# A change to a kernel

A Trainium2 kernel in Tile. Each change is traced through the code before it is run; then its result is given, and at the end why.

## The inputs

From the reference program:

~~~python
kernel_name = 'mk_metaformer_d4_conv_nchw128_50a030'
~~~

The reference program's inputs, by name, type and shape:

~~~text
x: float32 [4, 128, 64, 64]
L0_conv_w_reduce: float32 [32, 128]
L0_conv_b_reduce: float32 [32]
L0_conv_w_span: float32 [392, 32]
L0_conv_b_span: float32 [392]
L0_ffn_W: float32 [128, 128]
L0_ffn_V: float32 [128, 128]
L0_ffn_gamma: float32 [128]
L0_ffn_beta: float32 [128]
L1_conv_w_off: float32 [18, 128, 3, 3]
L1_conv_b_off: float32 [18]
L1_conv_w_mod: float32 [9, 128, 3, 3]
L1_conv_b_mod: float32 [9]
L1_conv_weight: float32 [128, 128, 3, 3]
L1_conv_bias: float32 [128]
L1_ffn_gate_w: float32 [64, 128]
L1_ffn_gate_b: float32 [64]
L1_ffn_weight1: float32 [64, 129, 512]
L1_ffn_weight2: float32 [64, 513, 128]
L2_conv_reweight: float32 [124, 128, 3, 3]
L2_conv_conv_w: float32 [4, 128, 3, 3]
L2_ffn_gate_w: float32 [64, 128]
L2_ffn_gate_b: float32 [64]
L2_ffn_weight1: float32 [64, 129, 512]
L2_ffn_weight2: float32 [64, 513, 128]
L3_conv_w_qkv: float32 [384, 128]
L3_conv_w_out: float32 [128, 128]
L3_conv_b_out: float32 [128]
L3_ffn_router_w: float32 [128, 8]
L3_ffn_router_b: float32 [8]
L3_ffn_expert_w: float32 [8, 128, 128]
L3_ffn_expert_b: float32 [8, 128]
~~~

## The kernel

This version passes the check below. Parts that the changes do not touch are left out, as marked.

~~~python
from contextlib import ExitStack
from functools import partial
import concourse.bass as bass
import concourse.tile as tile
from concourse import mybir
from concourse.masks import make_identity
from concourse._compat import with_exitstack
F32 = mybir.dt.float32
BF16 = mybir.dt.bfloat16
I32 = mybir.dt.int32
U32 = mybir.dt.uint32
AF = mybir.ActivationFunctionType
# ... lines 13 to 17 left out
P = 128
B, H, W = 4, 64, 64
N = H * W
CH = 512
NCH = N // CH
ROWS = CH // W
NT = N // P
class Net:
# ... lines 26 to 41 left out
    def row_of_ones(self, n, j):
        return self.ident[0:n, j : j + 1].to_broadcast([n, P])
    def chunk(self, b, c):
        return self.xs[:, b, c * CH : (c + 1) * CH]
    def layernorm(self, batches, eps, dst, sb, ps, banks=2, deep=1):
        self.centred(batches, eps, dst, sb, ps, banks, deep)()
    def centred(self, batches, eps, dst, sb, ps, banks=2, deep=1):
# ... lines 49 to 53 left out
        for j, (b, c) in enumerate(todo):
# ... lines 55 to 58 left out
            sq = sb.tile([P, CH], F32, name="ln_sq", tag="ln_sq", bufs=4)
            nc.scalar.activation(sq, pd, AF.Square)
            squares.append(sq)
# ... lines 62 to 74 left out
        def scaled():
            for j, (b, c) in enumerate(todo):
                rows = slice(32 * (j % 4), 32 * (j % 4) + 32)
                own = 32 * (j % 4) + j // 4
                pb = ps.tile([P, CH], F32, name="ln_r", tag="pd", bufs=banks)
                nc.tensor.matmul(
                    pb,
                    self.ident[rows, own : own + 1].to_broadcast([32, P]),
# ... lines 83 to 87 left out
                nc.vector.tensor_mul(d, d, as_shape(pb, d))
        return scaled
    def normed(self, b, eps, dst, sb, bank):
# ... lines 91 to 102 left out
        for c in range(NCH):
# ... lines 104 to 107 left out
            sq = sb.tile([P, CH], F32, name="ln_sq", tag="ln_sq", bufs=6)
            nc.scalar.activation(as_shape(sq, d), d, AF.Square)
            squares.append(sq)
# ... lines 111 to 118 left out
        for c in range(NCH):
            rows = slice(32 * (c % 4), 32 * (c % 4) + 32)
            own = 32 * (c % 4) + c // 4
            pb = bank()
            nc.tensor.matmul(
                pb, self.ident[rows, own : own + 1].to_broadcast([32, P]), rstd[rows], start=True, stop=True
            )
            d = dst(c)
            nc.vector.tensor_mul(d, d, as_shape(pb, d))
            if c % 2:
                yield
    def normed_groups(self, n, eps, sb, bank, scaled, by_scalar):
        nc = self.nc
        PN = n * NCH
        ds, rstds = {}, {}
        def stat(p, j, pv, squares):
# ... lines 135 to 137 left out
            if by_scalar[p]:
                nc.scalar.copy(d, pd)
            else:
                nc.vector.tensor_copy(d, pd)
            sq = sb.tile([P, CH], F32, name="ln_sq", tag="ln_sq", bufs=6)
            nc.scalar.activation(sq, pd, AF.Square)
            squares.append(sq)
# ... lines 145 to 154 left out
        def scale(p, r):
            pbs = []
            for q in range(4):
                rows = slice(32 * q, 32 * q + 32)
                own = 32 * q + r
                pb = bank("pb")
                nc.tensor.matmul(
                    pb, self.ident[rows, own : own + 1].to_broadcast([32, P]), rstds[p][rows], start=True, stop=True
                )
                pbs.append(pb)
            for q, pb in enumerate(pbs):
                j = 4 * r + q
                scaled(n * p + j // NCH, j % NCH, ds.pop((p, j)), pb)
        for p in range(B // n):
# ... lines 169 to 179 left out
            rstds[p] = rstd
# ... lines 181 to 186 left out
def padded_pair(net, pool, pad, name, n=2):
    side = H + 2 * pad
    out = []
    for i in range(n):
# ... lines 191 to 193 left out
        out.append(t)
    return out
def involution(net):
    tc, nc, ins = net.tc, net.nc, net.ins
    K, DIL, PAD, CR = 7, 2, 6, 32
# ... lines 199 to 205 left out
    with ExitStack() as ctx:
        dram = ctx.enter_context(tc.tile_pool(name="inv_dram", bufs=1, space=bass.MemoryType.DRAM))
        image = dram.tile([B, P, SIDE * SIDE + EXTRA], F32, name="inv_image")
        reds = dram.tile([B, NCH // 4, P, CH], F32, name="inv_reds")
        held = ctx.enter_context(tc.tile_pool(name="inv_in", bufs=2))
# ... lines 211 to 216 left out
        def reading(band, seen, red):
# ... lines 218 to 220 left out
            for k in range(TAPS):
                rows = slice(k * CR, (k + 1) * CR)
# ... lines 223 to 233 left out
        with tc.tile_pool(name="inv_a", bufs=2) as sb, tc.tile_pool(name="inv_a_ps", bufs=2, space=PSUM) as ps:
# ... lines 235 to 249 left out
            for m in range(TAPS * 2):
                nc.sync.dma_start(
                    bias[m * 16 : (m + 1) * 16].rearrange("p u n -> p (u n)"),
                    ins["L0_conv_b_span"][m : m + 1, :].to_broadcast([16, UNITS * BLOCKS]),
                )
            def bank(tag="pd"):
                return ps.tile([P, CH], F32, name=f"inv_{tag}", tag=tag, bufs={"pd": 2, "pv": 1, "pb": 4, "pr": 1}[tag])
            def inside(b, c):
                row = rows[(b * NCH + c) % len(rows)]
                return row, row[:, :, PAD : PAD + W]
# ... lines 260 to 268 left out
            def scaled(b, c, d, pb):
# ... lines 270 to 273 left out
                row, to = inside(b, c)
                nc.vector.tensor_mul(to, as_shape(d, to), as_shape(pb, to))
                first = (PAD + c * ROWS) * SIDE
                nc.sync.dma_start(
                    image[b, :, first : first + ROWS * SIDE], row.rearrange("p r x -> p (r x)")
                )
            loaded.append(band_tiles())
            first_band = reading(0, *loaded[0])
            with tc.manual_schedule(engines=ORDERED):
# ... lines 283 to 285 left out
                loaded.append(load(1))
        sb = ctx.enter_context(tc.tile_pool(name="inv", bufs=2))
        ps = ctx.enter_context(tc.tile_pool(name="inv_ps", bufs=1, space=PSUM))
        wspan = wspan.rearrange("p (i f n m) -> p i f n m", i=K, f=2, n=BLOCKS)
        wtap = [sb.tile([P, K, BLOCKS, 2 * t, 16], F32, name=f"wtap{t}", bufs=1) for t in (4, 3)]
        for half, eng in enumerate((nc.vector, nc.gpsimd)):
            m = 2 * (TAPS - half)
            for blk in range(BLOCKS):
                eng.tensor_copy(
                    wtap[half][:, :, blk], wspan[:, :, half, blk, 0:m].unsqueeze(3).to_broadcast([P, K, m, 16])
# ... lines 296 to 301 left out
        def make(unit, seen, red, n):
# ... lines 303 to 306 left out
            for blk in pair:
                prods.append(sb.tile([P, 2, CH], F32, name="inv_prod", tag="inv_prod", bufs=10))
            for h in range(2):
                for blk, prod in zip(pair, prods):
                    pk = ps.tile([P, CH], F32, name="inv_pk", tag="pk", bufs=6)
                    rg = slice(CR * (2 * (blk % 2) + h), CR * (2 * (blk % 2) + h) + CR)
# ... lines 313 to 320 left out
                    by = bias[0:m, unit, blk : blk + 1]
                    if blk == 1 or (blk == 3 and h == 0):
                        nc.scalar.activation(prod[0:m, h], pk[0:m], AF.Identity, bias=by)
                        nc.gpsimd.tensor_mul(of, view, of)
                    else:
                        nc.vector.scalar_tensor_tensor(
                            out=of, in0=as_shape(pk[0:m], of), scalar=by, in1=view, op0=ALU.add, op1=ALU.mult
# ... lines 328 to 341 left out
        with tc.manual_schedule(engines=ORDERED):
            late = []
            for band in range(B * H // BAND):
# ... lines 345 to 355 left out
                if band + 2 < B * H // BAND:
                    loaded.append(load(band + 2))
            for work in late:
                add(*work)
def recurrence(net, beside):
# ... lines 361 to 365 left out
    with ExitStack() as ctx:
        sb = ctx.enter_context(tc.tile_pool(name="rnn", bufs=1))
# ... lines 368 to 392 left out
        def scaled(b, c, d, pb):
            to = xn[:, :, b, c * PART : (c + 1) * PART].rearrange("p t s -> p s t")
            nc.vector.tensor_mul(to, as_shape(d, to), as_shape(pb, to))
        with (
            tc.tile_pool(name="rnn_a", bufs=1) as sa,
            tc.tile_pool(name="rnn_a_ps", bufs=1, space=PSUM) as pa,
            tc.manual_schedule(engines=ORDERED),
        ):
            def bank(tag="pd"):
                return pa.tile([P, CH], F32, name=f"rnn_{tag}", tag=tag, bufs={"pd": 3, "pv": 1, "pb": 4}[tag])
            pt = bank("pb")
# ... lines 404 to 407 left out
            pt = bank("pb")
# ... lines 409 to 429 left out
        ps = ctx.enter_context(tc.tile_pool(name="rnn_ps", bufs=2, space=PSUM))
# ... lines 431 to 471 left out
class Sampling:
    HATS, PICKED = (3, 4), 7
    def __init__(self, net, one, dram):
# ... lines 475 to 477 left out
        self.kept = [dram.tile([NCH, P, CH], F32, name=f"dcn_kept{b}") for b in range(B)]
        self.all_idx = [dram.tile([NCH, P, 4 * KK], I32, name=f"dcn_all_idx{b}") for b in range(B)]
        self.all_w = [dram.tile([NCH, P, 16 * KK], F32, name=f"dcn_all_w{b}") for b in range(B)]
        self.tables = [dram.tile([SIDE * SIDE + 1, 2, P], F32, name=f"dcn_table{b}") for b in range(B)]
# ... lines 482 to 497 left out
        for axis in range(2):
            grid = one.tile([P, NT, KK], I32, name="dcn_grid", tag="dcn_grid")
            for half in range(2):
                p = slice(64 * half, 64 * half + 64)
# ... lines 502 to 508 left out
            self.grids.append(t)
# ... lines 510 to 516 left out
        for k in range(len(self.HATS)):
            j = k * self.PICKED
            nc.vector.tensor_copy(self.cols[:, k, :], picks[:, j : j + 1].to_broadcast([P, P]))
            for p in range(3):
                two = picks[:, j + 1 + 2 * p : j + 3 + 2 * p].unsqueeze(2).to_broadcast([P, 2, P // 2])
# ... lines 522 to 526 left out
        for half in range(2):
            p = slice(64 * half, 64 * half + 64)
# ... lines 529 to 546 left out
def recurrence_and_deformable(net):
    with ExitStack() as ctx:
        dram = ctx.enter_context(net.tc.tile_pool(name="dcn_dram", bufs=1, space=bass.MemoryType.DRAM))
        one = ctx.enter_context(net.tc.tile_pool(name="dcn_early", bufs=1))
        deformable(net, recurrence(net, lambda: Sampling(net, one, dram)))
def deformable(net, sampling):
# ... lines 553 to 560 left out
    BANKS = {"pt": 2, "out": 1, "pd": 1, "pv": 1, "by": 2}
# ... lines 562 to 564 left out
    with ExitStack() as ctx:
        one = ctx.enter_context(tc.tile_pool(name="dcn", bufs=1))
        sb = ctx.enter_context(tc.tile_pool(name="dcn_s", bufs=2))
        ps = ctx.enter_context(tc.tile_pool(name="dcn_ps", bufs=2, space=PSUM))
# ... lines 569 to 573 left out
        for i in range(2):
            t = one.tile([P, CH], BF16, name=f"dcn_rowt{i}", bufs=1)
            nc.gpsimd.memset(t, 0.0)
            rowts.append(t)
# ... lines 578 to 582 left out
        def plan(b):
            def bank(tag="pd" if b else "pt"):
                return ps.tile([P, CH], F32, name=f"dcn_{tag}", tag=tag, bufs=BANKS[tag])
            def inside(c):
                return xp[:, PAD + c * ROWS : PAD + (c + 1) * ROWS, PAD : PAD + W]
            half, rstds = range(NCH // 2), []
            def centred(c, squares):
# ... lines 590 to 595 left out
                sq = sb.tile([P, CH], F32, name="ln_sq", tag="ln_sq", bufs=4)
                nc.scalar.activation(as_shape(sq, d), d, AF.Square)
                squares.append(sq)
            def deviations(squares):
# ... lines 600 to 607 left out
                rstds.append(rstd)
                yield
            def inverted(h):
                for i in range(4):
                    part = rstds[h][:, i * P : (i + 1) * P]
# ... lines 613 to 615 left out
                for i in range(4):
                    nc.tensor.transpose(pt[:, i * P : (i + 1) * P], rstds[h][:, i * P : (i + 1) * P], net.ident)
# ... lines 618 to 623 left out
            def scaled(c):
                rows = slice(32 * (c % 4), 32 * (c % 4) + 32)
                pb = bank()
                nc.tensor.matmul(
                    pb,
                    net.ident[rows, rows.start : rows.start + 1].to_broadcast([32, P]),
                    rstds[c // 4][rows],
# ... lines 631 to 635 left out
                nc.vector.tensor_mul(d, d, as_shape(pb, d))
                yield
            xts = []
            def turned(c):
# ... lines 640 to 642 left out
                else:
                    nc.scalar.copy(xt[:, 0, :], xts[-1][:, ROWS, :])
                xts.append(xt)
                for r0 in range(0, ROWS, 4):
# ... lines 647 to 651 left out
                    nc.scalar.copy(xt[:, r0 + 1 : r0 + 5, :], pt)
# ... lines 653 to 730 left out
        def places(b, off):
            frac, row = [], new("row")
# ... lines 733 to 735 left out
            at = slice(H0, H0 + NH)
            for axis in range(2):
                pos, low, lowi, over = new("pos"), new("low"), new("lowi", I32), new("over")
                frac.append(new(f"frac{axis}"))
# ... lines 740 to 761 left out
                if axis == 0:
                    nc.vector.tensor_scalar(row, low, float(SIDE), float(SIDE + 1), op0=ALU.mult, op1=ALU.add)
                else:
                    nc.vector.tensor_add(row, row, low)
                yield
            idx = new("idx", I32)
            nc.vector.tensor_copy(idx, row)
# ... lines 769 to 776 left out
            nc.vector.tensor_tensor(
                rows_of, apart.to_broadcast(shape), sampling.steps[:, :, :, 1:].to_broadcast(shape), ALU.add
# ... lines 779 to 782 left out
            nc.vector.tensor_mul(rows_of, rows_of, mask[:, :, at].unsqueeze(3).to_broadcast(shape))
# ... lines 784 to 811 left out
        def taken(rows, idx, c, k, i):
# ... lines 813 to 821 left out
            by = near_w[:, c % 2, i : i + 2, k, :].unsqueeze(3).to_broadcast([P, 2, 4, P])
            nc.vector.tensor_mul(near, near, by)
# ... lines 824 to 839 left out
        def fold(b, tile, turned):
            pf = ps.tile([P, CH], F32, name="dcn_pf", tag="by", bufs=BANKS["by"])
# ... lines 842 to 846 left out
        def hats(b, c, po, pieces, turned):
            def picked(which):
                by = ps.tile([P, CH], F32, name="dcn_by", tag="by", bufs=BANKS["by"])
                nc.tensor.matmul(by, which, rowt, start=True, stop=True)
                return by
            def across(k):
                by = picked(sampling.cols[:, k, :])
                hx = hxs[k] = sb.tile([P, CH], F32, name="dcn_hx", tag="dcn_hx", bufs=NH)
                nc.scalar.activation(hx, by, AF.Abs, bias=sampling.steps[:, 0, 0, 0:1])
            def bent(k):
                nc.scalar.activation(hxs[k], hxs[k], AF.Relu, bias=sampling.ones, scale=-1.0)
            def weighted(k, p):
                by = bys.pop(0)
                sq = sqs[k, p] = sb.tile([P, CH], F32, name="dcn_square", tag="dcn_square", bufs=4)
                nc.vector.tensor_mul(sq, hxs[k], by)
            def sampled(k, p):
                sq = sqs.pop((k, p))
                for i in range(Q4):
                    tile = Q4 * c + i - 1 + p
                    if 0 <= tile < NT:
                        cols = slice(i * P, (i + 1) * P)
                        nc.tensor.matmul(
                            po[0][:, cols], folded[tile][:, k * P : (k + 1) * P], sq[:, cols], start=False, stop=False,
# ... lines 870 to 872 left out
            pr = ps.tile([P, CH], BF16, name="dcn_pr", tag="by", bufs=BANKS["by"])
# ... lines 874 to 879 left out
            nc.scalar.copy(rowt[0:n], pr[0:n])
# ... lines 881 to 887 left out
            bys.append(picked(sampling.lines[:, 0, 0, :]))
            yield
            for m, (k, p) in enumerate(todo):
                weighted(k, p)
                if m + 1 < len(todo):
                    k1, p1 = todo[m + 1]
                    bys.append(picked(sampling.lines[:, k1, p1, :]))
# ... lines 895 to 906 left out
        with tc.manual_schedule(engines=ORDERED):
# ... lines 908 to 916 left out
            def at(lag, do, *args):
                later.setdefault(n + lag, []).append(partial(do, *args))
            def turn_back(k, pt, po, b, c):
                st = sb.tile([P, CH], F32, name="dcn_st", tag="st")
                nc.scalar.copy(st, pt[0])
# ... lines 922 to 944 left out
            for b in range(B):
# ... lines 946 to 955 left out
                for c in range(NCH):
                    nc.vector.tensor_copy(near_w[:, c % 2], w[:, Q4 * c : Q4 * c + Q4])
                    po = {}
                    busy.append(hats(b, c, po, pieces, turned))
# ... lines 960 to 982 left out
def deformable_in_full(net, sampling):
    tc, nc = net.tc, net.nc
    KK, Q4 = 9, 4
    with (
        tc.tile_pool(name="dfull", bufs=2) as sb,
        tc.tile_pool(name="dfull_ps", bufs=2, space=PSUM) as ps,
    ):
        for b in range(B):
            table = sampling.squares(sampling.tables[b])
            with tc.For_i(0, NCH, 1) as c:
                idx = sb.tile([P, Q4, KK], I32, name="dfull_idx", tag="idx")
                w = sb.tile([P, Q4, KK, 4], F32, name="dfull_w", tag="w")
                x = sb.tile([P, CH], F32, name="dfull_x", tag="x")
                nc.sync.dma_start(
                    idx.rearrange("p t k -> p (t k)"),
                    sampling.all_idx[b][bass.ds(c, 1)].rearrange("o p j -> (o p) j"),
                )
                nc.sync.dma_start(
                    w.rearrange("p t k q -> p (t k q)"),
                    sampling.all_w[b][bass.ds(c, 1)].rearrange("o p j -> (o p) j"),
                )
                nc.sync.dma_start(x, sampling.kept[b][bass.ds(c, 1)].rearrange("o p t -> (o p) t"))
                po = ps.tile([P, CH], F32, name="dfull_out", tag="out")
                for k in range(KK):
                    pt = ps.tile([P, CH], F32, name="dfull_pt", tag="pt")
                    for i in range(Q4):
                        g = sb.tile([P, 4, P], F32, name="dfull_g", tag="g")
                        nc.gpsimd.indirect_dma_start(
                            out=g.rearrange("p q c -> p (q c)"),
                            out_offset=None,
                            in_=table,
                            in_offset=bass.IndirectOffsetOnAxis(ap=idx[:, i, k : k + 1], axis=0),
                        )
                        nc.vector.tensor_mul(g, g, w[:, i, k, :].unsqueeze(2).to_broadcast([P, 4, P]))
                        for q in range(4):
                            nc.tensor.matmul(
                                pt[:, i * P : (i + 1) * P],
                                g[:, q, :],
                                net.ident,
                                start=q == 0,
                                stop=q == 3,
                            )
                    st = sb.tile([P, CH], F32, name="dfull_st", tag="st")
                    nc.scalar.copy(st, pt)
                    nc.tensor.matmul(po, sampling.wk[:, k, :], st, start=k == 0, stop=k == KK - 1)
                nc.vector.scalar_tensor_tensor(
                    out=x, in0=po, scalar=sampling.bias, in1=x, op0=ALU.add, op1=ALU.add
                )
                nc.sync.dma_start(sampling.kept[b][bass.ds(c, 1)].rearrange("o p t -> (o p) t"), x)
            nc.sync.dma_start(as_chunks(net.xs[:, b, :]), sampling.kept[b].rearrange("c p t -> p c t"))
def expert_choice(net, layer):
    tc, nc, ins = net.tc, net.nc, net.ins
    E, D, HID = 64, P, 512
    NH = HID // P
    EG = 4
    GROUPS = E // EG
    CG = P // EG
    PAIRS = B // 2
    K, ROW = 8, P + 16
    EARLY, LATE = 4, 1
    GONE = -3.0e38
    w1, w2 = ins[f"L{layer}_ffn_weight1"], ins[f"L{layer}_ffn_weight2"]
# ... lines 1045 to 1050 stand in the diff
        nc.sync.dma_start(gate, ins[f"L{layer}_ffn_gate_w"])
        gbias = keep.tile([P, 1], F32, name="moe_gbias")
        b2 = keep.tile([P, D], F32, name="moe_b2")
        for i in range(2):
            nc.sync.dma_start(gbias[i * E : (i + 1) * E], ins[f"L{layer}_ffn_gate_b"])
            nc.sync.dma_start(b2[i * E : (i + 1) * E], w2[:, HID, :])
        b1 = keep.tile([E, HID], F32, name="moe_b1")
        nc.sync.dma_start(b1, w1[:, D, :])
        b1t = keep.tile([P, NH, E], F32, name="moe_b1t")
        pooled = keep.tile([P, E, B], F32, name="moe_pooled")
        FROM = E - EG
        back = keep.tile([P, PAIRS, FROM + P], F32, name="moe_back")
        nc.gpsimd.memset(back, 0.0)
        for b in range(B):
            at = FROM + E * (b % 2)
            nc.gpsimd.tensor_copy(back[:, b // 2, at : at + EG], net.ident[:, b:P:CG])
        chosen = [keep.tile([P, N], F32, name=f"moe_chosen{i}") for i in range(PAIRS)]
        totals = [keep.tile([P, 1], F32, name=f"moe_total{i}") for i in range(PAIRS)]
        cgate = keep.tile([D, E], F32, name="moe_cgate")
        behind = keep.tile([P, 1], F32, name="moe_behind")
        nc.gpsimd.memset(behind[0:E], 0.0)
        nc.gpsimd.memset(behind[E:P], float(N))
        tops = {}
        negs = [keep.tile([P, 1], F32, name=f"moe_neg{p}") for p in range(PAIRS)]
        def mark(p):
            lg = chosen[p]
            nc.vector.match_replace(out=lg, in_to_replace=tops[p], in_values=lg, imm_value=GONE)
        def choose(p, exps):
            lg = chosen[p]
            nc.vector.scalar_tensor_tensor(
                out=lg, in0=lg, scalar=GONE, in1=exps, op0=ALU.is_equal, op1=ALU.mult
            )
        def load(g):
            wp = early if g % (EARLY + LATE) < EARLY else late
            e0 = g * EG
            t1 = wp.tile([D, EG, HID], F32, name="moe_w1", tag="w1")
            nc.sync.dma_start(t1, w1[e0 : e0 + EG, 0:D, :].rearrange("e d h -> d e h"))
            t2 = wp.tile([P, EG, NH * D], F32, name="moe_w2", tag="w2")
            nc.sync.dma_start(t2, w2[e0 : e0 + EG, 0:HID, :].rearrange("e (p i) o -> p e (i o)", i=NH))
            return t1, t2
        weights = [load(g) for g in range(EARLY)]
        with (
            tc.tile_pool(name="moe_a", bufs=2) as sb,
            tc.tile_pool(name="moe_a_ps", bufs=3, space=PSUM) as ps,
            tc.manual_schedule(engines=ORDERED),
        ):
            def bank(tag, name):
                return ps.tile([P, CH], F32, name=f"moe_{name}", tag=tag, bufs={"a": 3, "b": 3}.get(tag, 1))
            stats = {}
            def stat(p, j):
                if j == 0:
                    stats[p] = (bank("pv", "pv"), [])
# ... lines 1103 to 1109 stand in the diff
                    variances(p, j // 4 - 1)
            def variances(p, r):
                pv, squares = stats[p]
                for q in range(4):
                    nc.tensor.matmul(
                        pv[32 * q : 32 * q + 32],
                        net.ewin[:, 31 - r : 63 - r],
                        squares[4 * r + q],
                        start=r == 0,
                        stop=r == 3,
                    )
            rstds, turned = {}, {}
            def scales(p):
                variances(p, 3)
                rstd = sb.tile([P, CH], F32, name="moe_rstd", tag="moe_rstd")
                nc.scalar.activation(rstd, stats[p][0], AF.Sqrt, bias=net.eps[1e-5])
                rstds[p] = rstd
            def inverted(p):
                nc.vector.reciprocal(rstds[p], rstds[p])
            def turn_scales(p):
                pt = bank("a", "pr")
                for k in range(4):
                    nc.tensor.transpose(pt[:, k * P : (k + 1) * P], rstds[p][:, k * P : (k + 1) * P], net.ident)
                turned[p] = sb.tile([P, 2, NCH, 4], F32, name="moe_turned", tag="moe_turned")
                nc.vector.tensor_copy(
# ... lines 1135 to 1154 stand in the diff
            for q in range(4):
                group = slice(32 * q, 32 * q + 32)
                for r in range(2):
                    for i in range(2):
                        at = 32 * q + 2 * i + r
                        nc.gpsimd.tensor_copy(
                            own[group, r, i * E : (i + 1) * E], net.ident[group, at : at + 1].to_broadcast([32, E])
                        )
            def rows(b, c):
                p, i = divmod(b, 2)
                pt = bank("b", "pt")
                for t in range(4):
                    tok = slice((4 * c + t) * P, (4 * c + t + 1) * P)
                    nc.tensor.transpose(pt[:, t * P : (t + 1) * P], net.xs[:, b, tok], net.ident)
                xt = xts[(b * NCH + c) % len(xts)]
                nc.scalar.copy(xt[:, :, 0:P], pt.rearrange("p (t d) -> p t d", d=P))
                nc.scalar.copy(xt[:, :, P], turned[p][:, i, c, :])
                first = i * N + c * CH
                nc.sync.dma_start(tables[p][first : first + CH, :].rearrange("(t p) r -> p t r", p=P), xt)
            places, shares, asked = {}, {}, {}
            def largest(p):
                top = keep.tile([P, K], F32, name=f"moe_top{p}")
                nc.vector.max(out=top, in_=chosen[p])
                tops[p] = top
                place = sb.tile([P, K], U32, name="moe_place", tag="moe_place")
                nc.vector.max_index(out=place, in_max=top, in_values=chosen[p])
                row = sb.tile([P, K], F32, name="moe_row", tag="moe_row")
                nc.vector.tensor_copy(row, place)
                nc.vector.tensor_scalar(row, row, behind, None, op0=ALU.add)
                places[p] = sb.tile([P, K], I32, name="moe_idx", tag="moe_idx")
                nc.vector.tensor_copy(places[p], row)
# ... lines 1186 to 1192 stand in the diff
                shares[p] = sb.tile([P, K], F32, name="moe_share", tag="moe_share")
                nc.scalar.activation(shares[p], tops[p], AF.Exp, bias=negs[p])
                nc.vector.tensor_reduce(totals[p], sums[p], AX.X, ALU.add)
            def ask(p, j):
                if j == 0:
                    asked[p] = sb.tile([P, K, ROW], F32, name="moe_asked", tag="moe_asked")
                nc.gpsimd.indirect_dma_start(
                    out=asked[p][:, j, :],
                    out_offset=None,
                    in_=tables[p],
                    in_offset=bass.IndirectOffsetOnAxis(ap=places[p][:, j : j + 1], axis=0),
                )
            def pool(p):
                nc.vector.reciprocal(totals[p], totals[p])
                nc.vector.tensor_scalar_mul(shares[p], shares[p], totals[p])
                acc = bank("acc", "acc")[:, 0 : 2 * E]
                for j in range(K):
                    diag = sb.tile([P, P], F32, name="moe_diag", tag="moe_diag", bufs=4)
                    nc.vector.tensor_scalar(
                        diag,
                        net.ident,
                        shares[p][:, j : j + 1],
                        asked[p][:, j, P : P + 1],
                        op0=ALU.mult,
                        op1=ALU.mult,
                    )
                    nc.tensor.matmul(acc, asked[p][:, j, 0:P], diag, start=j == 0, stop=j == K - 1)
                raw = sb.tile([P, 2 * E], F32, name="moe_raw", tag="moe_raw")
                nc.scalar.copy(raw, acc)
                pc = bank("a", "pc")[:, 0 : 2 * E]
                nc.tensor.matmul(pc, net.cent, raw, start=True, stop=True)
                nc.vector.tensor_copy(
                    pooled[:, :, 2 * p : 2 * p + 2], pc.rearrange("p (i e) -> p e i", e=E)
                )
            for j in range(2 * NCH):
# ... lines 1228 to 1234 stand in the diff
            nc.tensor.matmul(pg[:, 0:E], net.cent, gate, start=True, stop=True)
            nc.vector.tensor_copy(cgate, pg[:, 0:E])
# ... lines 1237 to 1258 stand in the diff
                rows(3, c)
                ask(0, c)
            for c in range(NCH):
                exponentials(1, c)
            denominators(1)
            for j in range(K):
                ask(1, j)
            pool(0)
            pg = bank("b", "pb").rearrange("p (i c) -> p i c", i=NH)
            for i in range(NH):
                nc.tensor.transpose(pg[:, i, 0:E], b1[:, i:HID:NH], net.ident[0:E, 0:E])
            nc.vector.tensor_copy(b1t, pg[:, :, 0:E])
            pool(1)
        ob = ctx.enter_context(tc.tile_pool(name="moe_out", bufs=1))
        ots = [ob.tile([P, D], F32, name=f"moe_ot{i}") for i in range(PAIRS)]
        with (
            tc.tile_pool(name="moe_b", bufs=2) as sb,
            tc.tile_pool(name="moe_b_ps", bufs=2, space=PSUM) as ps,
            tc.tile_pool(name="moe_w_b", bufs=LATE) as late,
            tc.manual_schedule(engines=ORDERED),
        ):
            def first(g):
                e0 = g * EG
                t1, t2 = weights.pop(0) if weights else load(g)
                ph = phs[g % 2]
                for j in range(EG):
                    nc.tensor.matmul(
                        ph[j * CG : j * CG + B], pooled[:, e0 + j, :], t1[:, j, :], start=True, stop=True
                    )
                hs = sb.tile([P, HID], F32, name="moe_hs", tag="hs")
                nc.scalar.copy(hs, ph)
                return hs, t2
            def turn(g, hs):
                e0 = g * EG
                pt = ps.tile([P, NH, EG, CG], F32, name="moe_pt2", tag="pt2")
                for i in range(NH):
                    nc.tensor.transpose(pt[:, i].rearrange("p j k -> p (j k)"), hs[:, i:HID:NH], net.ident)
                act = sb.tile([P, NH, EG, B], F32, name="moe_act", tag="act", bufs=3)
                nc.vector.tensor_add(
                    act,
                    pt[:, :, :, 0:B],
                    b1t[:, :, e0 : e0 + EG].unsqueeze(3).to_broadcast([P, NH, EG, B]),
                )
                nc.scalar.activation(act, act, AF.Gelu)
                return act
            def second(g, act, t2):
                po = pos[g % 2]
                for i in range(NH):
                    for j in range(EG):
                        nc.tensor.matmul(
# ... lines 1309 to 1352 left out
        with tc.tile_pool(name="moe_c_ps", bufs=8, space=PSUM) as ps:
            for p in range(PAIRS):
                for c in range(NCH):
                    for i in range(2):
                        py = ps.tile([P, CH], F32, name="moe_py", tag="py")
                        part = slice(i * E, (i + 1) * E)
# ... lines 1359 to 1363 left out
def convolution(net):
# ... lines 1365 to 1370 left out
    with (
        tc.tile_pool(name="conv_dram", bufs=1, space=bass.MemoryType.DRAM) as dram,
        tc.tile_pool(name="conv", bufs=2) as sb,
        tc.tile_pool(name="conv_ps", bufs=2, space=PSUM) as ps,
    ):
        spread = [dram.tile([NCH, CH], F32, name=f"conv_spread{b}") for b in range(B)]
# ... lines 1377 to 1382 left out
        for t in terms:
            for row in (0, SIDE - 1):
                nc.gpsimd.memset(t[:, :, row, :], 0.0)
# ... lines 1386 to 1398 left out
        def bank(tag="pd"):
            return ps.tile([P, CH], F32, name=f"conv_{tag}", tag=tag, bufs={"pd": 4, "po": 3, "pv": 1}[tag])
        def clipped(b):
# ... lines 1402 to 1415 left out
            for c in range(NCH):
# ... lines 1417 to 1420 left out
                sq = sb.tile([P, CH], F32, name="ln_sq", tag="ln_sq", bufs=6)
                nc.scalar.activation(sq, pd, AF.Square)
                squares.append(sq)
# ... lines 1424 to 1436 left out
            if b:
                for r in range(2):
                    nc.sync.dma_start(spread[b][4 * r : 4 * r + 4, :], rstd[r:P:32])
                ways = []
                def way(c):
                    by = sb.tile([P, CH], F32, name="conv_by", tag="conv_by", bufs=4)
                    nc.sync.dma_start(by, spread[b][c : c + 1, :].to_broadcast([P, CH]))
                    ways.append(by)
                for c in range(4):
                    way(c)
                for _ in range(5):
                    yield
            for r in range(2):
                pbs = ways[4 * r : 4 * r + 4] if b else []
                for q in range(0 if b else 4):
                    rows = slice(32 * q, 32 * q + 32)
                    own = 32 * q + r
                    pb = bank()
                    nc.tensor.matmul(
                        pb,
                        net.ident[rows, own : own + 1].to_broadcast([32, P]),
# ... lines 1458 to 1461 left out
                    pbs.append(pb)
                for q, pb in enumerate(pbs):
                    d = inside(4 * r + q)
                    nc.vector.tensor_mul(d, d, as_shape(pb, d))
                    if b and r == 0:
                        way(4 + q)
                    nc.vector.tensor_scalar(d, d, -1.0, 1.0, op0=ALU.max, op1=ALU.min)
                    if q % 2:
                        yield
                        first = PAD + (4 * r + q - 1) * ROWS
                        rows = slice(first, first + 2 * ROWS)
# ... lines 1473 to 1503 left out
def attention(net):
# ... lines 1505 to 1510 left out
    with ExitStack() as ctx:
        dram = ctx.enter_context(tc.tile_pool(name="att_dram", bufs=1, space=bass.MemoryType.DRAM))
        waiting = [dram.tile([P, N], F32, name=f"att_waiting{b}") for b in range(B)]
        keys = [dram.tile([P, N], F32, name=f"att_keys{b}") for b in range(B)]
        kept = dram.tile([B, P, N], F32, name="att_kept")
        spread = dram.tile([B, NCH, CH], F32, name="att_spread")
        one = ctx.enter_context(tc.tile_pool(name="att", bufs=1))
# ... lines 1518 to 1531 left out
        with tc.tile_pool(name="att_w_ps", bufs=1, space=PSUM) as ps:
# ... lines 1533 to 1537 left out
        with tc.tile_pool(name="att_s", bufs=2) as sb, tc.tile_pool(name="att_ps", bufs=1, space=PSUM) as ps:
            ks = sb.tile([P, N], F32, name="att_k", bufs=1)
            vals = sb.tile([P, NT, P], F32, name="att_vals", bufs=1)
            def bank(dtype=F32):
                return ps.tile([P, CH], dtype, name="att_m", tag="m", bufs=1)
# ... lines 1543 to 1547 left out
            def by_halves(out, w, x):
                for h in range(2):
                    part = slice(h * CH // 2, (h + 1) * CH // 2)
                    for q in range(4):
                        r = slice(32 * q, 32 * q + 32)
# ... lines 1553 to 1565 left out
            def project(b, bank):
# ... lines 1567 to 1571 left out
                for c in range(NCH):
                    pd = bank()
                    yield from by_halves(pd, net.cent, net.chunk(b, c))
                    sq = sb.tile([P, CH], F32, name="att_sq", tag="att_sq", bufs=4)
                    nc.scalar.activation(sq, pd, AF.Square)
                    squares.append(sq)
                    yield
                    if c % 4 == 3:
                        pv = bank()
                        r = c // 4
                        for h in range(2):
                            part = slice(h * CH // 2, (h + 1) * CH // 2)
# ... lines 1584 to 1616 left out
                nc.sync.dma_start(spread[b].rearrange("c (k p) -> (c k) p", p=P), lines)
                ways = []
                def way(c):
                    by = sb.tile([P, CH], F32, name="att_by", tag="att_by")
                    nc.sync.dma_start(by, spread[b, c : c + 1].to_broadcast([P, CH]))
                    ways.append(by)
                way(0)
                way(1)
                yield
                for c in range(NCH):
                    cols = slice(c * CH, (c + 1) * CH)
                    pk = bank()
                    yield from by_halves(pk, cw[:, P : 2 * P], net.chunk(b, c))
                    if b == 0:
                        nc.vector.tensor_mul(ks[:, cols], ways[c], pk)
                    else:
                        k = sb.tile([P, CH], F32, name="att_kq", tag="att_kq")
                        nc.vector.tensor_mul(k, ways[c], pk)
# ... lines 1635 to 1640 left out
                    nc.vector.scalar_tensor_tensor(
                        out=q, in0=pq, scalar=SCALE, in1=ways[c], op0=ALU.mult, op1=ALU.mult
                    )
                    if c + 2 < NCH:
                        way(c + 2)
# ... lines 1646 to 1655 left out
            def values(b, c, half):
# ... lines 1657 to 1669 left out
                if half == 1:
                    nc.vector.tensor_mul(
                        vals[:, QT * c : QT * (c + 1), :],
                        pv,
                        state[b][1][:, c, :].unsqueeze(2).to_broadcast([P, QT, P]),
                    )
            lows, shifts = {}, {}
            def begin(g, two):
# ... lines 1678 to 1680 left out
                for j in range(2):
                    h = 2 * two + j
                    r = slice(h * DH, (h + 1) * DH)
# ... lines 1684 to 1696 left out
            def spread_shift(g):
                pb = bank()
                nc.tensor.matmul(pb[:, 0:2], net.row_of_ones(32, 0), high, start=True, stop=True)
                shifts[g] = sb.tile([P, 2], F32, name="att_shift", tag="att_shift")
                nc.vector.tensor_copy(shifts[g], pb[:, 0:2])
            def scores(g, t, ex):
# ... lines 1703 to 1705 left out
                for h in range(HEADS):
                    r = slice(h * DH, (h + 1) * DH)
# ... lines 1708 to 1717 left out
            def product(block, t, ex):
                if t == 0:
                    block["pv"] = ps.tile([P, CH], F32, name="att_pv", tag="pv", bufs=1)
                for h in range(HEADS):
                    r = slice(h * DH, (h + 1) * DH)
# ... lines 1723 to 1745 left out
            def total(block, half):
                if half == 0:
                    block["po"] = bank()
                part = slice(half * CH // 2, (half + 1) * CH // 2)
# ... lines 1750 to 1768 left out
            def project_out(block, g, half):
# ... lines 1770 to 1772 left out
                part = slice(half * CH // 2, (half + 1) * CH // 2)
                for h in range(HEADS):
                    r = slice(h * DH, (h + 1) * DH)
# ... lines 1776 to 1781 left out
            with tc.manual_schedule(engines=ORDERED):
# ... lines 1783 to 1797 left out
                def at(slot, do, *args):
                    queue.setdefault(slot, []).append(partial(do, *args))
# ... lines 1800 to 1868 left out
def attention_in_full(net, kept, flag, cw, wo, bo, ones_f):
# ... lines 1870 to 1873 left out
    with (
        tc.tile_pool(name="full", bufs=1) as one,
        tc.tile_pool(name="full_s", bufs=2) as sb,
        tc.tile_pool(name="full_ps", bufs=1, space=PSUM) as ps,
    ):
# ... lines 1879 to 1885 left out
        def bank(dtype=F32):
            return ps.tile([P, CH], dtype, name="full_b", tag="b", bufs=4)
        def head(h):
            return slice(h * DH, (h + 1) * DH)
        def prepared(c):
            cols = slice(c * CH, (c + 1) * CH)
            pd = bank()
            nc.tensor.matmul(pd, net.cent, xb[:, cols], start=True, stop=True)
            sq = sb.tile([P, CH], F32, name="full_sq", tag="sq")
            nc.scalar.activation(sq, pd, AF.Square)
            pv = bank()
            nc.tensor.matmul(pv, net.ewin[:, 31:32].to_broadcast([P, P]), sq, start=True, stop=True)
            by = sb.tile([P, CH], F32, name="full_by", tag="by")
            nc.scalar.activation(by, pv, AF.Sqrt, bias=net.eps[1e-6])
            nc.vector.reciprocal(by, by)
            d = sb.tile([P, CH], F32, name="full_d", tag="d")
            nc.vector.tensor_mul(d, by, pd)
            return d
        def projected(c, d):
            cols = slice(c * CH, (c + 1) * CH)
# ... lines 1906 to 1912 left out
            for t in range(QT):
                tok = slice(t * P, (t + 1) * P)
                nc.tensor.matmul(pv[:, tok], d[:, tok], cw[:, 2 * P : 3 * P], start=True, stop=True)
            nc.vector.tensor_copy(vals[:, QT * c : QT * (c + 1), :], pv.rearrange("p (t c) -> p t c", c=P))
        def lowest(c):
            low = sb.tile([P, QT, HEADS], F32, name="full_low", tag="low")
            for t in range(QT):
                tok = slice(c * CH + t * P, c * CH + (t + 1) * P)
# ... lines 1921 to 1940 left out
        def attended(c, rows):
            cols = slice(c * CH, (c + 1) * CH)
# ... lines 1943 to 1979 left out
def top2_experts(net):
    tc, nc, ins = net.tc, net.nc, net.ins
    E, Q4 = 8, 4
    QUADS = B * NCH // Q4
    with ExitStack() as ctx:
        one = ctx.enter_context(tc.tile_pool(name="top2", bufs=1))
        sb = ctx.enter_context(tc.tile_pool(name="top2_s", bufs=2))
        ps = ctx.enter_context(tc.tile_pool(name="top2_ps", bufs=2, space=PSUM))
# ... lines 1988 to 1990 left out
        nc.sync.dma_start(br[:, 0, :], ins["L3_ffn_router_b"].to_broadcast([P, E]))
        be = one.tile([P, Q4, P], F32, name="top2_be")
# ... lines 1993 to 2002 left out
        for i in range(2):
            t = one.tile([P, Q4, P], F32, name=f"top2_gates{i}")
            nc.vector.memset(t, 0.0)
            gates.append(t)
            t = one.tile([P, Q4, P], BF16, name=f"top2_pieces{i}")
            nc.gpsimd.memset(t, 0.0)
            pieces.append(t)
# ... lines 2010 to 2018 left out
        own = one.tile([P, E], BF16, name="top2_own")
        nc.gpsimd.tensor_copy(own, ours)
        def bank(tag):
            return ps.tile([P, CH], F32, name=f"top2_{tag}", tag=tag, bufs={"pw": 4}.get(tag, 2))
# ... lines 2023 to 2025 left out
        def of_token(t):
            return t.unsqueeze(2).to_broadcast([P, 16, E])
        def first_best(lg, name):
            most = small(f"most{name}")
            nc.vector.tensor_reduce(most, lg, AX.X, ALU.max)
            hit = small(f"hit{name}", E)
            nc.vector.tensor_tensor(hit, lg, of_token(most), ALU.is_equal)
# ... lines 2033 to 2038 left out
        def centred_weights():
            pc = bank("pd")
            nc.tensor.matmul(pc[:, 0:32], net.cent, wr, start=True, stop=True)
            nc.scalar.copy(cwr, pc[:, 0:32])
            for i in range(2):
                pc = bank("pw")
                half = slice(4 * i, 4 * i + 4)
                nc.tensor.matmul(pc, net.cent, we[:, half, :].rearrange("p e c -> p (e c)"), start=True, stop=True)
                nc.vector.tensor_copy(cwe[:, half, :].rearrange("p e c -> p (e c)"), pc)
        def choose(pt, halves, g, split):
# ... lines 2049 to 2059 left out
            lg = small("lg", E)
            lg4 = lg.rearrange("p (k q) e -> p k q e", q=Q4)
            nc.vector.tensor_mul(lg4, v[:, :, :, 0:E], rstd.unsqueeze(3).to_broadcast([P, Q4, Q4, E]))
            nc.vector.tensor_add(lg, lg, br.to_broadcast([P, 16, E]))
            yield
            most0, hit0 = yield from first_best(lg, 0)
            yield
            rest = small("rest", E)
            nc.vector.scalar_tensor_tensor(
                out=rest, in0=hit0, scalar=-3e38, in1=lg, op0=ALU.mult, op1=ALU.add
# ... lines 2070 to 2086 left out
            for i in range(2):
                nc.vector.tensor_copy(dst[:, 1, i], src[:, i])
                left = sb.tile([P, Q4, Q4, 4], F32, name="top2_left", tag="top2_left")
                nc.vector.tensor_mul(left, src[:, i], rstd.unsqueeze(3).to_broadcast([P, Q4, Q4, 4]))
# ... lines 2091 to 2097 left out
        def prepare(quad):
# ... lines 2099 to 2108 left out
            pl = bank("pd")
            for q in range(Q4):
                nc.tensor.matmul(
                    pl[32 * q : 32 * q + 32], cwr, net.chunk(b, r * Q4 + q), start=True, stop=True
                )
            lt = sb.tile([P, CH], F32, name="top2_lt", tag="top2_lt")
            nc.scalar.copy(lt, pl)
            yield
            pt = bank("pd")
            for k in range(Q4):
                tok = slice(k * P, (k + 1) * P)
# ... lines 2120 to 2127 left out
            nc.scalar.copy(gt, pg)
            yield
            pb = ps.tile([P, CH], BF16, name="top2_pb", tag="pd", bufs=2)
            for k in range(Q4):
                nc.tensor.transpose(pb[:, k * P : (k + 1) * P], split[:, k, :], ident_b)
            gb = sb.tile([P, CH], BF16, name="top2_gb", tag="top2_gb")
            nc.scalar.copy(gb, pb)
            made[quad] = (gt, gb)
            yield
        def gated(quad, q, i):
# ... lines 2138 to 2140 left out
            for j in range(4):
                rows = slice(32 * j, 32 * j + 32)
                pw = bank("pw")
                nc.tensor.matmul(
                    pw,
                    own[rows, 2 * q + i : 2 * q + i + 1].to_broadcast([32, P]),
# ... lines 2147 to 2150 left out
                out.append(pw)
# ... lines 2152 to 2252 left out
~~~

## The check

Each version is built for the chip and then run in the instruction-level simulator with its race detector on. The run must end, and the outputs must be finite and agree with the reference within bounds. A version can fail by a data race, a semaphore race, a deadlock, NaN or inf, wrong values, a read of memory that it has not written, or a refusal by the build. The simulator fills memory that was never written with NaN and refuses most reads of bytes that still belong to an earlier tile. Tile gives a tile its slot at its first write; tiles of one tag take their slots in the order in which the code first writes them, while other ready work may be reordered; a deadlock over slots is found when the kernel is built. The race detector takes semaphore waits and drains, with what follows from them, as order. Queue order serves between TensorE's matmuls and transposes, except in the row-tile case below; on another engine it does not order a compute instruction's write after an earlier compute instruction's read, whatever the distance. It also counts as data races, when nothing orders them, two engines on one PSUM bank and 32-partition quadrant, reads included; two matmuls from different row tiles of one tiling mode into one bank and quadrant; and two Pool instructions in which different Q7 cores both read or both write the same 16 partitions, the cores being counted from each operand's start partition. A wait on an engine's compute instruction covers its earlier compute instructions. Most reads of SBUF or PSUM bytes last written under another tensor's name are refused, padding included.

## Change 1, to the kernel above

~~~diff
--- before.py
+++ after.py
@@ -1045,6 +1045,7 @@
     with ExitStack() as ctx:
         dram = ctx.enter_context(tc.tile_pool(name="moe_dram", bufs=1, space=bass.MemoryType.DRAM))
         tables = [dram.tile([2 * N, ROW], F32, name=f"moe_table{p}") for p in range(PAIRS)]
+        spread = dram.tile([2 * NCH, CH], F32, name="moe_spread")
         keep = ctx.enter_context(tc.tile_pool(name="moe", bufs=1))
         early = ctx.enter_context(tc.tile_pool(name="moe_w", bufs=EARLY))
         gate = keep.tile([D, E], F32, name="moe_gate")
@@ -1103,7 +1104,7 @@
                 pv, squares = stats[p]
                 pd = bank("a", "pd")
                 nc.tensor.matmul(pd, net.cent, net.chunk(2 * p + j // NCH, j % NCH), start=True, stop=True)
-                sq = sb.tile([P, CH], F32, name="moe_sq", tag="moe_sq", bufs=5)
+                sq = sb.tile([P, CH], F32, name="moe_sq", tag="moe_sq", bufs=4)
                 nc.scalar.activation(sq, pd, AF.Square)
                 squares.append(sq)
                 if j % 4 == 1 and j > 4:
@@ -1135,20 +1136,39 @@
                     turned[p].rearrange("p i (a q) k -> p k q (i a)", q=4),
                     pt.rearrange("p (k q r) -> p k q r", q=4, r=32)[:, :, :, 0:4],
                 )
+            ways = []
+            def spread_scales():
+                for r in range(4):
+                    nc.sync.dma_start(spread[4 * r : 4 * r + 4, :], rstds[1][r:P:32])
+                for c in range(2):
+                    way(c)
+            def way(c):
+                by = sb.tile([P, CH], F32, name="moe_by", tag="moe_by")
+                for i in range(2):
+                    row = i * NCH + c
+                    nc.sync.dma_start(by[i * E : (i + 1) * E], spread[row : row + 1, :].to_broadcast([E, CH]))
+                ways.append(by)
             def logits(p, c):
-                pb, pl = bank("b", "rb"), bank("a", "pl")
-                q = c % 4
-                rows = slice(32 * q, 32 * q + 32)
-                nc.tensor.matmul(pb, own[rows, c // 4, :], rstds[p][rows], start=True, stop=True)
+                pl = bank("a", "pl")
+                if p == 0:
+                    pb = bank("b", "rb")
+                    q = c % 4
+                    rows = slice(32 * q, 32 * q + 32)
+                    nc.tensor.matmul(pb, own[rows, c // 4, :], rstds[p][rows], start=True, stop=True)
                 for i in range(2):
                     nc.tensor.matmul(
                         pl[i * E : (i + 1) * E], cgate, net.chunk(2 * p + i, c), start=True, stop=True
                     )
                 lg = chosen[p][:, c * CH : (c + 1) * CH]
-                nc.scalar.copy(lg, pb)
-                nc.vector.tensor_mul(lg, lg, pl)
+                if p == 0:
+                    nc.scalar.copy(lg, pb)
+                    nc.vector.tensor_mul(lg, lg, pl)
+                else:
+                    nc.vector.tensor_mul(lg, ways[c], pl)
+                    if c + 2 < NCH:
+                        way(c + 2)
                 nc.scalar.activation(lg, lg, AF.Identity, bias=gbias)
-            xts = [sb.tile([P, 4, ROW], F32, name=f"moe_xt{i}", bufs=1) for i in range(5)]
+            xts = [sb.tile([P, 4, ROW], F32, name=f"moe_xt{i}", bufs=1) for i in range(4)]
             for t in xts:
                 nc.gpsimd.memset(t[:, :, P:ROW], 0.0)
             own = sb.tile([P, 2, 2 * E], F32, name="moe_own", bufs=1)
@@ -1186,7 +1206,7 @@
                 nc.vector.tensor_scalar_mul(negs[p], top[:, 0:1], -1.0)
             sums = [sb.tile([P, NCH], F32, name=f"moe_sums{p}", bufs=1) for p in range(PAIRS)]
             def exponentials(p, c):
-                sq = sb.tile([P, CH], F32, name="moe_sq", tag="moe_sq", bufs=5)
+                sq = sb.tile([P, CH], F32, name="moe_sq", tag="moe_sq", bufs=4)
                 lg = chosen[p][:, c * CH : (c + 1) * CH]
                 nc.scalar.activation(sq, lg, AF.Exp, bias=negs[p], accum_out=sums[p][:, c : c + 1])
             def denominators(p):
@@ -1228,7 +1248,7 @@
                 stat(0, j)
             scales(0)
             inverted(0)
-            for j in range(5):
+            for j in range(4):
                 stat(1, j)
             turn_scales(0)
             pg = bank("b", "pg")
@@ -1237,22 +1257,20 @@
             for c in range(NCH):
                 logits(0, c)
             largest(0)
-            for j in range(5, 2 * NCH):
+            for j in range(4, 2 * NCH):
                 stat(1, j)
-                if j % 3 == 0:
-                    rows(0, j // 3 - 2)
             scales(1)
             inverted(1)
-            for c in range(4, NCH):
+            spread_scales()
+            for c in range(NCH):
                 rows(0, c)
-                exponentials(0, c - 4)
+            for c in range(NCH):
+                rows(1, c)
+                exponentials(0, c)
             turn_scales(1)
             for c in range(NCH):
                 logits(1, c)
-                if c < 4:
-                    exponentials(0, c + 4)
-                for n in (2 * c, 2 * c + 1):
-                    rows(1 + n // NCH, n % NCH)
+                rows(2, c)
             denominators(0)
             largest(1)
             for c in range(NCH):
~~~

### Trace

1. Hunks in order.
   - DRAM tile `spread` `[16, 512]` is added in `moe_dram`.
   - `moe_sq` in `stat` goes from 5 to 4 slots.
   - `spread_scales` and `way` are new, with SBUF tag `moe_by` (pool default of 2 slots). `logits` uses `ways` and `way` for `p == 1` and skips `pb` (PSUM tag "b").
   - `xts` goes from 5 to 4 tiles.
   - `moe_sq` in `exponentials` goes to 4 slots.
   - The early `stat(1, j)` calls go from 5 to 4.
   - The order of `rows`, `exponentials` and `stat(1, ...)` changes.

2. Names. `spread` is one DRAM tile, written only in `spread_scales` and read only in `way`. `ways` is created before either function runs. `way` is defined after `spread_scales`, but the first call comes much later. `moe_by` is not a tag used elsewhere in the printed part of this pool.

3. Which row of `rstds[1]` holds which chunk? `variances` writes `pv[32 * q : 32 * q + 32]` from `squares[4 * r + q]` with the window `net.ewin[:, 31 - r : 63 - r]`. The contents of `ewin` are left out. The old selector gives the layout independently: `at = 32 * q + 2 * i + r` is used with q = c % 4 and r = c // 4. For i = 1, c = 6 it takes partition 32·2 + 2 + 1 = 67, and square number 8 + 6 = 14 = 4·3 + 2 gives 32·2 + 3 = 67. So chunk j = 4r + q sits at partition 32q + r.

4. Do the DMAs keep that layout? `rstds[1][r:P:32]` takes partitions r, 32+r, 64+r and 96+r, which are chunks 4r to 4r+3, and the target is `spread[4 * r : 4 * r + 4, :]`, shape [4, 512] on both sides. For r = 0..3 this fills all 16 rows. `way(c)` reads row `i * NCH + c`: c = 0 reads rows 0 and 8, c = 7 reads rows 7 and 15. They go to `by[0:64]` and `by[64:128]`, matching `pl[i * E : (i + 1) * E]`. The partition step of 32 is in dim 0, the dim from which a DMA takes its partitions, and the source is SBUF, not PSUM. Layout and coverage agree.

5. Is the value the right one? `inverted(1)` puts the reciprocal in place before `spread_scales()`. The old path multiplied the reciprocal by a one-hot matrix; the new path copies its bytes. `nc.vector.tensor_mul(lg, ways[c], pl)` then forms the same product, and the bias follows in `AF.Identity`. The multiply has one SBUF and one PSUM input, within VectorE's limit of one PSUM tensor input.

6. Is the DRAM round trip ordered? The Trainium skill's DMA page says that two DMAs through one queue are not ordered for a read after a write; the completion semaphore is needed. `spread` is a tile from a pool, as `tables[p]` is, so the read in `way` is a tracked dependence on the writes. For the same reason `tensor_mul` waits for both half DMAs into `by`.

7. Slots of `moe_by`: `way(0)` and `way(1)` take both. `logits(1, 0)` multiplies by `ways[0]` and then calls `way(2)`; the slot is freed by a multiply already traced. At c = 5, `way(7)` follows the read of `ways[5]`. At c = 6 and 7, `if c + 2 < NCH` stops it. `ways[c]` always exists. On the sync queue `way(c + 2)` waits for multiply c, which waits for `pl` and for a DMA issued earlier. The `rows(2, c)` DMA comes behind it. No cycle results.

8. Can four `moe_sq` slots deadlock? `variances(p, 0)` is called at j = 5, after `sq4` and `sq5` are traced. `sq4` needs the slot of `sq0`, which `variances(0, 0)` frees. The TensorE order is pd4, pd5, variances 0. With three "a" banks, pd4 takes the bank of pd1 and pd5 that of pd2; both are released by squares 1 and 2, ahead of `sq4` on ScalarE. Variances 0 needs only squares 0 to 3. So it completes while `sq4` waits.

9. Middle and last trips. At j = 8, 9: `sq8` waits for variances 1, which stands behind pd9. pd9 needs the bank of pd6, released by square 6, which needed the slot of `sq2`, freed by variances 0. At j = 13: pd13 needs the bank of pd10, whose square took the slot of `sq6`, freed by variances 1. `scales` reads squares 12 to 15; square 15 reuses the slot of 11, freed at j = 13. Closed. The five-slot form already had `sq5` waiting for variances 0, so this wait existed one tile later.

10. The pair-1 pause. `stat(1, 0..3)` fills exactly four slots, freed by the pair-0 `variances(0, 3)`. Would a fifth call have blocked ScalarE before `logits(0, c)`? It would: its square would wait for variances 0 of pair 1, behind those logits on TensorE. The change from `range(5)` to `range(4)` removes that. Nothing between uses `moe_sq`. On resumption pd4, pd5 and variances 0 need "a" banks last read by the pair-0 multiplies, which wait on nothing from pair 1 after `stat(1, 3)`. The `pv` bank is first written there, after the `Sqrt` read of pair 0.

11. Row writes. `rows(0, c)` and `rows(1, c)` need `turned[0]`, made before. `rows(2, c)` needs `turned[1]`, made by `turn_scales(1)` just before its loop. `rows(3, c)` follows. All 32 chunks are written once. `ask(0, c)` comes after all of `tables[0]`, and `ask(1, j)` after all of `tables[1]`. `xts[... % len(xts)]` adapts to four; reuse waits for the DMA four calls back, already traced. The memset loop covers all four padding columns.

12. Exponentials. Pair 0 now runs c = 0..7 in one loop, after `largest(0)` and before `denominators(0)`, so all 8 columns of `sums[0]` are written. The lines setting `negs[0]` stand before the call. Their `moe_sq` tiles have no later reader and are preceded by `scales(1)`, which frees the squares.

13. PSUM. `logits(1, c)` drops tag "b", so `pl` alone is used there. The two `pl` matmuls write separate 64-partition halves, and the bank is reused only after the multiply. The row-tiled `pb` writes for `p == 0` are unchanged, each read by a ScalarE copy before its bank passes on. Bank count stays 3 + 3 + 1 + 1 = 8.

14. SBUF bytes per partition: `moe_sq` −2048, one `xt` −4·144·4 = −2304, `moe_by` +2·2048 = +4096. Net −256, so demand does not rise.

15. Weighing. No fault was found. The riskiest new access is the read of `spread` in `way` behind the four strided writes; `spread = dram.tile(...)` makes it tracked, and `4 * r + q` matches `i * NCH + c`. Next is the four-slot square ring, closed by step 8's order and `range(4)`. The forecast is a pass, with small doubt over the left-out `ORDERED`.

Verdict before the run: it passes the check (chance of passing: 90 in 100).

### Result

The version passed the check.

## Why change 1 passed

A near version deadlocked:

~~~text
DeadlockException: Deadlock detected!
Tile moe_sq_24945 (needed by I-24946, InstActivation from kernel.py::1108) is waiting for a slot of tag 'moe_sq' (without tag= or offset=, a tile's tag is its name) of pool 'moe_a' (bufs=4); all of that tag's slots are held by moe_sq_24929, moe_sq_24933, moe_sq_24937, moe_sq_24941.
Tile moe_w1_25749 (needed by I-25750, InstDMACopy from kernel.py::1088) is waiting for a slot of tag 'w1' of pool 'moe_w' (bufs=4); all of that tag's slots are held by moe_w1_24791, moe_w1_24795, moe_w1_24799, moe_w1_24803.
[cut]
~~~

From that version to this one:

~~~diff
--- before.py
+++ after.py
@@ -1249,5 +1249,5 @@
             scales(0)
             inverted(0)
-            for j in range(5):
+            for j in range(4):
                 stat(1, j)
             turn_scales(0)
@@ -1258,5 +1258,5 @@
                 logits(0, c)
             largest(0)
-            for j in range(5, 2 * NCH):
+            for j in range(4, 2 * NCH):
                 stat(1, j)
             scales(1)
~~~

The place most easily broken is the four-slot `moe_sq` ring across the pause between `stat(1, ...)` and its continuation. Pair 0's `variances(0, 3)` frees the slots, and `for j in range(4): stat(1, j)` fills exactly four. Pair 1 frees none until `variances(1, 0)`, traced at j = 5, after all of `logits(0, c)`.

The near version kept `range(5)`. Its message shows `moe_sq_24945`, needed by `I-24946`, an `InstActivation`, waiting with four `moe_sq` tiles holding every slot of `bufs=4`. That is likely the fifth pair-1 square. On in-order ScalarE it stands ahead of `nc.scalar.copy(lg, pb)`. The "b" banks then stay unread, TensorE stops in the logits matmuls, and `variances(1, 0)` behind them never runs. The value of `ORDERED` is not printed, but the message agrees with this order. The waiting `moe_w1` tile is likely a consequence: its holders are released only in the later phase.

The deciding rule is in the code: squares issued before the pause and not freed by a `variances` traced before it must not exceed `bufs`. The kernel before the change had `bufs=5` with `range(5)`; here both are four. The second loop starts at 4, so each chunk is still done once. The deadlock was found while building, so nothing reached a chip.

The trace in hindsight. The forecast was right. Step 10 decided it: a fifth call's square would wait for pair 1's `variances` behind the logits, which the near version's deadlock bears out. Two side statements are false. Step 10 says "variances 0 need "a" banks"; `variances` writes `pv`, of tag "pv"; of the three it names, only pd4 and pd5 take "a". Step 11 says "all four padding columns"; `P:ROW` is 16 columns in each of the four token blocks. Neither carries the conclusion. The pass settles, for the simulator, the doubt over the left-out `ORDERED` and the `spread` round trip. Step 3 rightly took the row layout from the old selector instead of the unseen `ewin`.

To carry over. When a ring of slots is shortened in a kernel with a fixed engine order, count the tiles written and not yet freed before each pause against `bufs`, and check that their releasing reader does not stand behind work that waits for the next write.
